# A change to a kernel

A Trainium2 kernel in raw Bass. Each change is traced through the code before it is run; then its result is given, and at the end why.

## The inputs

From the reference program:

~~~python
kernel_name = 'mk_gnn_resnorm_d4_gnn_r32_2d9e6f'
~~~

The reference program's inputs, by name, type and shape:

~~~text
x: float32 [50000, 48]
src: int32 [50000]
dst: int32 [50000]
edge_attr_40: float32 [50000, 40]
edge_weight: float32 [50000]
edge_weight1: float32 [50000, 1]
node_type_119: int32 [50000]
node_vec: float32 [50000]
L1_gnn_W1: float32 [48, 40]
L1_gnn_b1: float32 [48]
L1_gnn_W2: float32 [48, 48]
L1_gnn_b2: float32 [48]
L1_gnn_emb: float32 [119, 32]
L1_gnn_adaptW: float32 [32, 32]
L1_gnn_gamma: float32 [48]
L1_gnn_beta: float32 [48]
L2_gnn_W: float32 [48, 48]
L2_gnn_b: float32 [48]
L3_gnn_W: float32 [48, 48]
L3_gnn_b: float32 [48]
L3_gnn_gamma: float32 [48]
L3_gnn_beta: float32 [48]
~~~

## The kernel

This version passes the check below. Parts that the changes do not touch are left out, as marked.

~~~python
import concourse.bass as bass
from concourse import mybir
from contextlib import ExitStack
F32 = mybir.dt.float32
I32 = mybir.dt.int32
BF16 = mybir.dt.bfloat16
FP16 = mybir.dt.float16
ALU = mybir.AluOpType
ACT = mybir.ActivationFunctionType
AX = mybir.AxisListType
P = 128
N = 50000
H = 48
GE = 32
R = 40
NEL = 119
T = 392
FULL = N // P
REST = N - FULL * P
U = 8
IT = T // U
Q = 4
W = 4
SEGS = [(0, 17, 2), (17, 34, 3), (34, IT, 4)]
TA = T + W
C0 = H + 1
C1 = H + 2
K0 = H + GE
K1 = H + GE + 1
TABLES = 4
CH = 14
NC = T // CH
BIG = 2.0 ** 120
KEY = 2.0 ** 100
PARTS = 3
EPS = 1e-5
AW = 6568
PI = 3.141592653589793
class Tally:
    def __init__(self, sem):
        self.sem, self.base, self.per, self.it, self.k = sem, 0, 0, 0, 0
    def value(self):
        return self.base + self.k + (self.it * self.per if self.per else 0)
    def add(self, ins, n=1):
        ins.then_inc(self.sem, n)
        self.k += n
        return self.value()
    def turn(self, it, per):
        if not self.per:
            self.base += self.k
        self.it, self.per, self.k = it, per, 0
    def close(self, turns):
        self.base += turns * self.per
        self.per, self.it, self.k = 0, 0, 0
class Own:
    def __init__(self, eng, sem):
        self.eng, self.sem, self.k = eng, sem, 0
    def value(self):
        return self.k
    def add(self, ins):
        ins.then_inc(self.sem, 1)
        self.k += 1
        return self.k
    def renew(self):
        if self.k:
            self.eng.wait_ge(self.sem, self.k)
            self.eng.sem_clear(self.sem)
            self.k = 0
def is_reg(v):
    return not isinstance(v, int)
def wait(eng, sem, v):
    if is_reg(v) or v > 0:
        eng.wait_ge(sem, v)
def turns(eng, n, body):
    body(0)
    with eng.Fori(1, n - 1) as i:
        body(i)
    body(n - 1)
def together(*chains):
    live = list(chains)
    while live:
        live = [c for c in live if next(c, live) is not live]
def segments(eng, body):
    for n, (a, b, w) in enumerate(SEGS):
        body(a, w, w)
        with eng.Fori(a + 1, b - 1) as i:
            body(i, w, w)
        body(b - 1, w, SEGS[n + 1][2] if n + 1 < len(SEGS) else None)
def build(nc, x, src, dst, attr, ew, ew1, ntype, nvec, W1, b1, W2, b2, emb, adaptW, gamma, beta,
          L2W, L2b, L3W, L3b, L3g, L3be, out):
    ctx = ExitStack()
    with ctx:
        def sb(name, shape, dt=F32):
            return ctx.enter_context(nc.sbuf_tensor(name, shape, dt))
        def sem(name):
            return ctx.enter_context(nc.semaphore(name))
        def dram(name, shape, dt=F32):
            return nc.dram_tensor(name, shape, dt, kind="Internal").ap()
# ... lines 99 to 101 left out
        tab3 = dram("tab3", (P * T, PARTS * H), BF16)
        aggs = [dram(f"agg{k}", (P * T + P, C1)) for k in range(TABLES)]
        rows_d = [dram(f"rows{a}", (T * P,)) for a in range(3)]
        srcemb = dram("srcemb", (P, T * GE))
# ... lines 106 to 110 left out
        X = sb("X", [P, T, H])
        ACC = sb("ACC", [P, TA * C0])
# ... lines 113 to 138 left out
        EU = wsm[0:NEL, 192:256]
# ... lines 140 to 150 left out
        RI = ACC[:, 0:1024].bitcast(I32).rearrange("p (a b e) -> p a b e", a=2, b=4)
        RF = ACC[:, 1024:3584].rearrange("p (a b e) -> p a b e", a=5, b=4)
# ... lines 153 to 157 left out
        def cut(n):
            nonlocal o
            o += n
            assert o <= AW, o
            return A1[:, o - n:o]
# ... lines 163 to 168 left out
        NS = 5
# ... lines 170 to 186 left out
        junk1 = prod[0][:, 0:P]
        zero = cut(U * C1)
        att = [ACC[:, 160 * s:160 * s + 160].rearrange("p (k c) -> p k c", k=Q) for s in range(2)]
        vse = [ACC[:, 320 + 128 * s:448 + 128 * s].rearrange("p (k c) -> p k c", k=Q) for s in range(2)]
        attT = [ACC[0:R, 600 + 512 * s:1112 + 512 * s] for s in range(2)]
        hid = [ACC[0:H + 1, 1700 + 512 * s:2212 + 512 * s] for s in range(2)]
        msg = [ACC[:, 2800 + 200 * s:3000 + 200 * s].rearrange("p (k c) -> p k c", k=Q) for s in range(2)]
        osum = [ACC[:, 3200 + 200 * s:3400 + 200 * s].rearrange("p (k c) -> p k c", k=Q) for s in range(2)]
        eqm = [ACC[:, 3600 + 512 * s:4112 + 512 * s].rearrange("p (k c) -> p k c", k=Q) for s in range(2)]
        uv = ACC[:, 4700:4828].rearrange("p (k c) -> p k c", k=Q)
        m1 = ACC[:, 4900:5092].rearrange("p (k c) -> p k c", k=Q)
# ... lines 198 to 203 left out
        NCOL = CH * H
# ... lines 205 to 209 left out
        sqrs = [sbuf_, ubuf]
        sums = [small, [A1[:, 5100 + 16 * a:5100 + 16 * a + CH] for a in range(8)]]
        mean0 = [A1[:, NCOL * a:NCOL * (a + 1)] for a in (4, 5)]
        exps0 = [A1[:, NCOL * a:NCOL * (a + 1)] for a in (6, 7)]
# ... lines 214 to 219 left out
        psum = ctx.enter_context(nc.psum_tensor("psum", [P, 8, 512], F32))
        CR = 52
        states = dram("states", (P * T + P, CR))
        statev = states[0:P * T, :].rearrange("(p j) c -> p (j c)", p=P)
        RA = A1[:, U * K1:U * K1 + 2800]
# ... lines 225 to 231 left out
        r_go, r_zero, r_init, r_ld, r_use, r_pl, r_x, r_ix, r_st, r_q, r_bk, r_lm, r_ex, r_w, r_mm, r_df, r_dx, \
            r_new, r_sc, r_dv, r_mf, r_mx = (sem("r_" + n) for n in (
                "go", "zero", "init", "ld", "use", "pl", "x", "ix", "st", "q", "bk", "lm", "ex", "w", "mm", "df",
                "dx", "new", "sc", "dv", "mf", "mx"))
        s_const = sem("s_const")
# ... lines 237 to 263 left out
        s_al = [sem(f"s_al{g}") for g in range(2)]
        s_at, s_ac, s_hd, s_si, s_gt, s_ms, s_eq, s_os, s_oc, s_sx, s_rs = (sem(n) for n in (
            "s_at", "s_ac", "s_hd", "s_si", "s_gt", "s_ms", "s_eq", "s_os", "s_oc", "s_sx", "s_rs"))
        s_sc = [sem(f"s_sc{k}") for k in range(U)]
        s_ld = [sem(f"s_ld{g}") for g in range(2)]
# ... lines 269 to 288 left out
        def in2(j):
            return is_reg(j) or 0 <= j < IT
        def pipeline(eng, body):
            for i in range(-2, 3):
                body(i)
            with eng.Fori(0, (IT - 5) // 2) as q:
                body(q * 2 + 3)
                body(q * 2 + 4)
            for i in range(IT - 2, IT + 2):
                body(i)
        block = ctx.enter_context(nc.Block())
        @block.sync
        def _(sp):
# ... lines 302 to 340 left out
            def load_z(m, s):
                n = min(U * P, N - U * P * (IT - 1)) if (not is_reg(m) and m == IT - 1) else U * P
                wait(sp, s_zo, m - 1)
                sp.dma_start(zb[s][:, 0:n], ntype[bass.ds(m * (U * P), n)].partition_broadcast(NEL)).then_inc(s_zl[s], 16)
            def store_z(m, s):
                sp.wait_ge(s_ze, m * 1 + 1)
                sp.wait_ge(s_zx, m * 1 + 1)
                sp.dma_start(tab0v[:, bass.ds(m * U, U), :], st0[s]).then_inc(s_zs[s], 16)
                sp.dma_start(tab1v[:, bass.ds(m * U, U), H:K1], stu[s]).then_inc(s_zs[s], 16)
# ... lines 350 to 361 left out
            def rows0(it):
                for g in range(2):
                    n = it * 2 + g
                    wait(sp, s_rdone, n - 1)
                    wait(sp, s_key, n * Q - Q)
                    for to, a in ((drow[g], 0), (lrow[g], 2)):
                        sp.dma_start(to, rows_d[a][bass.ds(n * (Q * P), Q * P)].partition_broadcast(P)).then_inc(s_rl[g], 16)
            def side0(it):
                for g in range(2):
                    for k in range(Q):
                        sp.wait_ge(s_ga[g * Q + k], it * 16 + 16)
                    sp.dma_start(srcemb[:, bass.ds(it * (U * GE) + g * Q * GE, Q * GE)].rearrange("p (k c) -> p k c", k=Q),
                                 gat[:, g * Q:(g + 1) * Q, H:K0]).then_inc(s_vs[g], 16)
                for k in range(TABLES):
                    sp.dma_start(aggv[k][:, bass.ds(it * (U * C1), U * C1)], zero[:, :]).then_inc(s_zero, 16)
            sp.wait_ge(s_rowd, 96)
            sp.wait_ge(s_acz, 1)
            for k in range(TABLES):
                sp.dma_start(aggs[k][P * T:P * T + P, :], zero[:, 0:C1]).then_inc(s_zero, 16)
            rows0(0)
            with sp.Fori(0, IT - 1) as it:
# ... lines 383 to 386 left out
            def out0(c):
                sp.wait_ge(s_n0, c * 1 + 1)
                sp.dma_start(tab1v[:, bass.ds(c * CH, CH), 0:H], X[:, bass.ds(c * CH, CH), :]).then_inc(s_t1, 16)
# ... lines 390 to 407 left out
            with sp.Fori(1, IT - 1) as it:
                load1(it)
            load1(IT - 1, True)
            for k in range(U):
                sp.wait_ge(s_sc[k], 16 * IT)
            def load_a(c, s):
                wait(sp, s_agg, c - 1)
                for k in range(TABLES):
                    sp.dma_start(aload[s][k], aggv[k][:, bass.ds(c * (CH * C1), CH * C1)]).then_inc(s_ld[s], 16)
            def store_a(c, s):
                sp.wait_ge(s_n1, c * 1 + 1)
                sp.dma_start(tab2v[:, bass.ds(c * CH, CH), :], stg[s].rearrange("p j b c -> p j (b c)")).then_inc(s_t2[s], 16)
# ... lines 420 to 429 left out
            def out2(it):
                sp.wait_ge(s_n2, it * 1 + 1)
                sp.dma_start(tab3v[:, bass.ds(it * U, U), :], stg[0][:, 0:U].rearrange("p j b c -> p j (b c)")).then_inc(s_t3, 16)
            turns(sp, IT, out2)
            residual(2)
            def out3(c):
                sp.wait_ge(s_n3, c * 1 + 1)
                sp.dma_start(out[bass.ds(c * (CH * P), CH * P), :].rearrange("(j p) c -> p j c", p=P),
                             X[:, bass.ds(c * CH, CH), :]).then_inc(s_out, 16)
# ... lines 439 to 447 left out
        def _(pool):
            own = Tally(s_pl)
            def link(ins):
                pool.wait_ge(s_pl, own.add(ins))
            def tick(v):
                if is_reg(v):
                    pool.sem_inc(s_tick)
# ... lines 455 to 458 left out
            link(pool.affine_select(out=tril[:, :], in_=tril[:, :], compare_op=ALU.is_gt, fill=0.0,
                                    base=0, pattern=[[-1, P]], channel_multiplier=1))
            link(pool.iota(iota[:, :], [[1, W * P]], base=0, channel_multiplier=0, allow_small_or_imprecise_dtypes=True))
            link(pool.iota(pcol[:, 6:7], [[1, 1]], base=0, channel_multiplier=1, allow_small_or_imprecise_dtypes=True))
            link(pool.iota(trash, [[1, 1]], base=P * T, channel_multiplier=1, allow_small_or_imprecise_dtypes=True))
            pool.memset(ones[:, :], 1.0).then_inc(s_const, 1)
            def gathers(table, to, index, it, g, free):
                free()
                pool.tensor_copy(idx[:, g, :], index[:, bass.ds(it * U + g * Q, Q)]).then_inc(s_pl, 1)
                own.k += 1
                pool.wait_ge(s_pl, own.value())
                tick(it)
                for k in range(Q):
                    pool.indirect_dma_start(to(g * Q + k), None, table[:, :],
                                            bass.IndirectOffsetOnAxis(ap=idx[:, g, k:k + 1], axis=0)).then_inc(s_ga[g * Q + k], 16)
# ... lines 474 to 488 left out
                        pool.indirect_dma_start(to, None, table[:, :],
                                                bass.IndirectOffsetOnAxis(ap=idx[:, 0, 0:1], axis=0)).then_inc(r_x, 16)
                        pool.wait_ge(r_ix, n + 1)
                        tick(i)
                        pool.indirect_dma_start(rst, None, states[:, :],
                                                bass.IndirectOffsetOnAxis(ap=idx[:, 1, 0:1], axis=0)).then_inc(r_st, 16)
                        pool.wait_ge(r_new, n + 1)
                        tick(i)
                        pool.indirect_dma_start(states[:, :], bass.IndirectOffsetOnAxis(ap=idxs[:, 0, 0:1], axis=0),
                                                rnew, None).then_inc(r_sc, 16)
                    turns(pool, T, body)
            pool.wait_ge(s_prep, 1)
            pool.wait_ge(s_zs[0], 32 * (IT // 2 + 1))
            pool.wait_ge(s_zs[1], 32 * (IT // 2))
            def free0(it, g):
                n = it * 2 + g
                if is_reg(it) or it > 0:
                    pool.wait_ge(s_vs[g], it * 16)
                    pool.wait_ge(s_sc0, n * 4 - 4)
                    for k in range(Q):
                        pool.wait_ge(s_ga[g * Q + k], it * 16)
                    tick(it)
            def body0(it):
                own.turn(it, 2)
                for g in range(2):
                    gathers(tab0, lambda k: gat[:, k, 0:K0], gsrc, it, g, lambda: free0(it, g))
            turns(pool, IT, body0)
            own.close(IT)
            residual(0, tab0)
            pool.wait_ge(s_t1, 16 * NC)
            pool.wait_ge(s_zero, 16 * TABLES * (IT + 1))
            def free1(it, g):
                n = it * 2 + g
                if is_reg(it) or it > 0:
                    pool.wait_ge(s_ms, n * 1 - 1)
                    for k in range(Q):
                        pool.wait_ge(s_ga[g * Q + k], it * 16 + 16 * IT)
                    tick(it)
            def scatter(it, g):
                n = it * 2 + g
                pool.wait_ge(s_oc, n * 1 + 1)
                pool.wait_ge(s_sx, n * 1 + 1)
                for k in range(Q):
                    wait(pool, s_sc[(1 - g) * Q + k], it * 16 + 16 * g)
                tick(it)
                for k in range(Q):
                    pool.indirect_dma_start(aggs[k][:, :], bass.IndirectOffsetOnAxis(ap=idxs[:, g, k:k + 1], axis=0),
                                            osum[g][:, k, :], None, compute_op=ALU.add).then_inc(s_sc[g * Q + k], 16)
            def body1(it, last=False):
                own.turn(it, 2)
                own.k = 1
                gathers(tab1, lambda k: gat[:, k, :], gdst, it, 1, lambda: free1(it, 1))
                scatter(it, 0)
                if not last:
                    own.turn(it + 1, 2)
                    gathers(tab1, lambda k: gat[:, k, :], gdst, it + 1, 0, lambda: free1(it + 1, 0))
                scatter(it, 1)
            own.turn(0, 2)
            gathers(tab1, lambda k: gat[:, k, :], gdst, 0, 0, lambda: None)
            body1(0)
            with pool.Fori(1, IT - 1) as it:
                body1(it)
            body1(IT - 1, True)
            own.close(IT)
            for layer in range(2):
                if layer == 0:
                    pool.wait_ge(s_t2[0], 16 * (NC // 2))
                    pool.wait_ge(s_t2[1], 16 * (NC // 2))
                else:
                    pool.wait_ge(s_t3, 16 * IT)
                def free2(it, g):
                    n = it * 2 + g
                    if is_reg(it) or it > 0:
                        pool.wait_ge(s_mm2[layer], n * 1 - 1)
                        for k in range(Q):
                            pool.wait_ge(s_ga[g * Q + k], it * 16 + 16 * IT * (2 + layer))
                        tick(it)
                def body2(it):
                    own.turn(it, 2)
                    for g in range(2):
                        gathers((tab2, tab3)[layer], lambda k: gatb[:, k].rearrange("p b c -> p (b c)"), gsrc, it, g, lambda: free2(it, g))
                turns(pool, IT, body2)
                own.close(IT)
                residual(1 + layer, (tab2, tab3)[layer])
        @block.scalar
        def _(act):
            def tick(v):
                if is_reg(v):
                    act.sem_inc(s_tick)
            def emb_out(m, s):
                act.wait_ge(s_zm, m * 1 + 1)
                if is_reg(m) or m > 1:
                    act.wait_ge(s_zs[s], 16 * (m - s))
                ps = psum[:, s, :].rearrange("p (t c) -> p t c", c=2 * GE)
                act.copy(st0[s][:, :, H:K0], ps[:, :, 0:GE])
                act.copy(stu[s][:, :, 0:GE], ps[:, :, GE:2 * GE]).then_inc(s_ze, 1)
            emb_out(0, 0)
            emb_out(1, 1)
# ... lines 587 to 598 left out
                    def body(i):
                        act.wait_ge(r_lm, i + 1)
                        act.activation(rw[:, H:H + 1], rc[6], ACT.Exp).then_inc(r_ex, 1)
                        act.wait_ge(r_df, i + 1)
                        act.activation(rd2, rd2, ACT.Exp).then_inc(r_dx, 1)
                    turns(act, T, body)
                    def merge(c):
                        act.wait_ge(r_mf, c + 1)
                        act.activation(rdf, rdf, ACT.Exp).then_inc(r_mx, 1)
                    turns(act, NC, merge)
            def keys0(it, g):
                n = it * 2 + g
                act.wait_ge(s_rl[g], it * 32 + 32)
                wait(act, s_rdone, n - 1)
                tick(it)
                for k in range(Q):
                    act.activation(keyd[g][:, k, :], drow[g][:, k * P:(k + 1) * P], ACT.Abs,
                                   bias=dcol[:, bass.ds(it * U + g * Q + k, 1)], scale=KEY).then_inc(s_key, 1)
            def factors0(it, g, W):
                act.wait_ge(s_df, it * 2 + g + 1)
                d = dif[:, g, :, 0:Q * W]
                n = (it * 2 + g) * 3
                act.activation(d[:, 1], d[:, 0], ACT.Relu).then_inc(s_dx, 1)
                act.wait_ge(s_dx, n + 1)
                act.activation(d[:, 0], d[:, 0], ACT.Relu, scale=-1.0).then_inc(s_dx, 1)
                act.wait_ge(s_dx, n + 2)
                act.activation(d, d, ACT.Exp, scale=-1.0).then_inc(s_dx, 1)
            def group0(it, g, W, after):
# ... lines 627 to 636 left out
                wait(act, s_mm, n - 1)
                act.copy(wpar[:, g * Q:(g + 1) * Q, 0, :], wrow[:, g * Q:(g + 1) * Q, :]).then_inc(s_hi, 1)
                if g:
                    factors0(it, 0, W)
# ... lines 641 to 645 left out
            def body0(it, w, after):
                before[0] = next((SEGS[n - 1][2] for n, (a, _, _) in enumerate(SEGS) if n and not is_reg(it) and a == it), None)
                group0(it, 0, w, after)
                group0(it, 1, w, after)
# ... lines 650 to 652 left out
            factors0(IT - 1, 1, SEGS[-1][2])
            residual(0)
            def norm(y, sq, sm, c, n=CH):
                act.wait_ge(s_cen, c + 1)
                act.activation(sq[:, 0:n * H], y[:, 0:n * H], ACT.Square).then_inc(s_sq, 1)
                act.wait_ge(s_var, c + 1)
                act.activation(sm[2][:, 0:n], sm[1][:, 0:n], ACT.Sqrt, bias=epsc, scale=1.0 / H).then_inc(s_std, 1)
            def nodes0(q, exps=True, norms=True):
                for s in range(2 if exps else 0):
                    c = q * 2 + s
                    act.wait_ge(s_y0, c + 1)
                    act.activation(exps0[s], mean0[s], ACT.Relu, scale=-1.0).then_inc(s_e0, 1)
                    act.wait_ge(s_e0, c * 2 + 1)
                    act.activation(exps0[s], exps0[s], ACT.Exp, scale=-1.0).then_inc(s_e0, 1)
                if norms:
                    norms2(q * 2 - 2, q * 2 - 1, sums0)
            def norms2(a, b, sums=sums):
                act.wait_ge(s_cen, a + 1)
                act.activation(sqrs[0], rows_[0], ACT.Square).then_inc(s_sq, 1)
                act.wait_ge(s_cen, b + 1)
                act.activation(sqrs[1], rows_[1], ACT.Square).then_inc(s_sq, 1)
                for sm, c in zip(sums, (a, b)):
                    act.wait_ge(s_var, c + 1)
                    act.activation(sm[2], sm[1], ACT.Sqrt, bias=epsc, scale=1.0 / H).then_inc(s_std, 1)
            nodes0(0, norms=False)
            with act.Fori(1, NC // 2) as q:
                nodes0(q)
            nodes0(NC // 2, exps=False)
            asked = Tally(s_ask)
            asked.base = 1
            def answer(o_, i_, f, **kw):
                asked.k += 1
                act.wait_ge(s_ask, asked.value())
                act.activation(o_, i_, f, **kw).then_inc(s_ans, 1)
            def group1(it, g):
                n = it * 2 + g
                act.wait_ge(s_at, n * 1 + 1)
                act.copy(attT[g], psum[0:R, g, :]).then_inc(s_ac, 1)
                act.wait_ge(s_hd, n * 1 + 1)
                act.activation(hid[g][0:H, :], psum[0:H, 2 + g, :], ACT.Silu, bias=b1c).then_inc(s_si, 1)
                act.wait_ge(s_os, n * 1 + 1)
                if is_reg(it) or it > 0:
                    for k in range(Q):
                        act.wait_ge(s_sc[g * Q + k], it * 16)
                act.copy(osum[g], psum[:, 6 + g, 0:Q * C1].rearrange("p (k c) -> p k c", k=Q)).then_inc(s_oc, 1)
            def body1(it):
                group1(it, 0)
                group1(it, 1)
            act.wait_ge(s_acz, 2)
            turns(act, IT, body1)
            def nodes1(q):
                c = q * 2
                for s in range(2):
                    act.wait_ge(s_deg, c + s + 1)
                    act.activation(sums[s][5], sums[s][4], ACT.Sqrt).then_inc(s_dst, 1)
                norms2(c * 2 + NC, c * 2 + NC + 1)
                norms2(c * 2 + NC + 2, c * 2 + NC + 3)
                for s in range(2):
                    act.wait_ge(s_pa, c + s + 1)
                    if is_reg(q) or q > 0:
                        act.wait_ge(s_t2[s], q * 16)
                    act.copy(stg[s][:, :, 0, :], v3(rows_[s])).then_inc(s_pb, 1)
                for s in range(2):
                    act.wait_ge(s_pc, c + s + 1)
                    act.copy(stg[s][:, :, 1, :], v3(rows_[s])).then_inc(s_pd, 1)
            def v3(b, n=CH):
                return b[:, 0:n * H].rearrange("p (j c) -> p j c", c=H)
            turns(act, NC // 2, nodes1)
            residual(1)
            answer(cj, tbuf[:, 0:T], ACT.Sqrt)
            answer(smax[:, 0:T], tbuf[:, 0:T], ACT.Sqrt)
            asked.base, asked.k = asked.base + asked.k, 0
            def nodes2(i):
                js = bass.ds((i - 2) * U, U)
                if in2(i - 2):
                    act.wait_ge(s_pa, i + NC - 1)
                    wait(act, s_t3, (i - 2) * 16)
                    tick(i)
                    act.copy(stg[0][:, 0:U, 0, :], acc[:, js, :]).then_inc(s_pb, 1)
                if in2(i + 1):
                    act.wait_ge(s_ntp, i + 2)
                    wait(act, s_nmm, i + 1)
                    act.copy(hT[0:2 * H, :], psum[0:2 * H, 0, :]).then_inc(s_ncp, 1)
                if in2(i - 2):
                    act.wait_ge(s_pc, i + NC - 1)
                    act.copy(stg[0][:, 0:U, 1, :], v3(pbuf, U)).then_inc(s_pd, 1)
                if in2(i - 1):
                    act.wait_ge(s_ntp2, i)
                    wait(act, s_nmm2, i - 1)
                    act.copy(hT2, psum[0:2 * H, 2, :]).then_inc(s_ncp2, 1)
                if in2(i):
                    norm(n2buf, sbuf_, sums[0], i + 3 * NC, U)
                    act.wait_ge(s_na2, i + 1)
                    tick(i)
                    act.copy(X[:, bass.ds(i * U, U), :], v3(x2buf, U)).then_inc(s_nx, 1)
            pipeline(act, nodes2)
            def squares3(q):
                for s in range(2):
                    c = q * 2 + s
                    act.wait_ge(s_bs, c + 1 + NC)
                    if is_reg(q) or q > 0:
                        act.wait_ge(s_bm, c - 1 + NC)
                    tick(c)
                    act.activation(v3(sqrs[s]), acc[:, bass.ds(c * CH, CH), :], ACT.Square).then_inc(s_bq, 1)
            turns(act, NC // 2, squares3)
            answer(ybuf[:, 0:H], tbuf[:, 0:H], ACT.Sqrt, bias=epsc, scale=1.0 / N)
            def nodes3(q):
                norms2(q * 2 + 3 * NC + IT, q * 2 + 3 * NC + IT + 1)
            turns(act, NC // 2, nodes3)
        @block.tensor
        def _(pe):
            tile = [slice(k * P, (k + 1) * P) for k in range(U)]
            def tick(v):
                if is_reg(v):
                    pe.sem_inc(s_tick)
            def residual(r):
                pe.wait_ge(s_flag, 3)
                more = pe.value_load(flag[0:1, 0:1], min_val=0, max_val=T * P)
                with pe.If(more > 0):
                    def body(i):
                        n = i + T * r
                        pe.wait_ge(r_q, n + 1)
                        tick(i)
                        mm = pe.matmul(psum[:, 0, 0:P], ones[:, :], rdk, start=True, stop=True)
                        if r == 0:
                            mm = pe.matmul(psum[:, 0, P:2 * P], ones[:, :], rdl, start=True, stop=True)
                        mm.then_inc(r_bk, 1)
                        pe.wait_ge(r_w, n + 1)
                        tick(i)
                        pe.matmul(psum[:, 1, 0:CR - 2], req, rw[:, 0:CR - 2], start=True, stop=True).then_inc(r_mm, 1)
                    turns(pe, T, body)
            pe.wait_ge(s_const, 1)
# ... lines 785 to 791 left out
            pe.wait_ge(s_cp, 1)
            pe.matmul(psum[0:NEL, 0, 0:GE], embT, adT, start=True, stop=True).then_inc(s_tp, 1)
            pe.wait_ge(s_rowf, 1)
            for a in range(5):
# ... lines 796 to 800 left out
            pe.wait_ge(s_flag, 1)
            pe.matmul(psum[:, 6, 0:T], ones[0:1, :], tmpc[0:1, :], start=True, stop=True).then_inc(s_bb, 1)
            pe.wait_ge(s_flag, 2)
            pe.transpose(psum[0:1, 7, 0:P], flagr[:, :], ident[:, :]).then_inc(s_bb, 1)
            def emb_mm(m, s):
                pe.wait_ge(s_zo, m * 1 + 1)
                wait(pe, s_ze, m - 1)
                for k in range(U):
                    mm = pe.matmul(psum[:, s, k * 2 * GE:(k + 1) * 2 * GE], zoh[s][:, tile[k]], EU, start=True, stop=True)
                mm.then_inc(s_zm, 1)
            emb_mm(0, 0)
            emb_mm(1, 1)
            with pe.Fori(1, IT // 2) as q:
                emb_mm(q * 2, 0)
                emb_mm(q * 2 + 1, 1)
            emb_mm(IT - 1, 0)
            def group0(it, g, W):
                n = it * 2 + g
                wait(pe, s_cmb, n - 1)
                pe.wait_ge(s_oh, n * Q + Q)
                pe.wait_ge(s_edge, n * 1 + 1)
                for k in range(Q):
                    for w in range(W):
                        at = (k * W + w) * NS
                        pe.matmul(psum[:, 4 + g, at:at + NS], oneh[:, g * Q + k, tile[w]], wst[:, g * Q + k, 0:NS],
                                  start=True, stop=True)
                pe.wait_ge(s_par, n * 1 + 1)
                for k in range(Q):
                    for w in range(W):
                        at = ((k % 2) * W + w) * C0
                        for b in range(PARTS):
                            mm = pe.matmul(psum[:, 2 * g + k // 2, at:at + C0], oneh[:, g * Q + k, tile[w]],
                                           wpar[:, g * Q + k, b, :], start=b == 0, stop=b == PARTS - 1)
                mm.then_inc(s_mm, 1)
            def body0(it, w, _):
                group0(it, 0, w)
                group0(it, 1, w)
            segments(pe, body0)
            residual(0)
            def group1(it, g):
                n = it * 2 + g
                pe.wait_ge(s_al[g], it * 48 + 48 if is_reg(it) or it < IT - 1 or g == 0 else it * 48 + 64)
                wait(pe, s_ac, n - 1)
                tick(it)
                for k in range(Q):
                    t = pe.transpose(psum[0:R, g, tile[k]], att[g][:, k, :], ident[:, :])
                t.then_inc(s_at, 1)
                pe.wait_ge(s_ac, n * 1 + 1)
                wait(pe, s_si, n - 1)
                tick(it)
                pe.matmul(psum[0:H, 2 + g, :], W1T, attT[g], start=True, stop=True).then_inc(s_hd, 1)
                pe.wait_ge(s_si, n * 1 + 1)
                wait(pe, s_ms, n - 1)
                for k in range(Q):
                    mm = pe.matmul(psum[:, 4 + g, k * H:(k + 1) * H], hid[g][:, tile[k]], W2T, start=True, stop=True)
                mm.then_inc(s_gt, 1)
                pe.wait_ge(s_ms, n * 1 + 1)
                pe.wait_ge(s_eq, n * 1 + 1)
                wait(pe, s_oc, n - 1)
                for k in range(Q):
                    mm = pe.matmul(psum[:, 6 + g, k * C1:(k + 1) * C1], eqm[g][:, k, :], msg[g][:, k, :], start=True, stop=True)
                mm.then_inc(s_os, 1)
            def body1(it):
                group1(it, 0)
                group1(it, 1)
            pe.wait_ge(s_acz, 2)
            turns(pe, IT, body1)
            def sum1(q):
                for s in range(2):
                    pe.wait_ge(s_ld[s], q * 64 + 64)
                    if is_reg(q) or q > 0:
                        pe.wait_ge(s_sum, q * 2 + s - 1)
                    tick(q)
                    for h in range(2):
                        half = slice(h * CH // 2 * C1, (h + 1) * CH // 2 * C1)
                        for k in range(TABLES):
                            mm = pe.matmul(psum[:, 2 * s + h, 0:CH // 2 * C1], ident[:, :], aload[s][k][:, half],
                                           start=k == 0, stop=k == TABLES - 1)
                    mm.then_inc(s_agg, 1)
            turns(pe, NC // 2, sum1)
            for layer in range(2):
                def group2(it, g, W):
                    n = it * 2 + g
                    wait(pe, s_cm2[layer], n - 1)
                    for k in range(Q):
                        pe.wait_ge(s_oh2[layer], it * U + g * Q + k + 1)
                        pe.wait_ge(s_ga[g * Q + k], it * 16 + 16 + 16 * IT * (2 + layer))
                        for w in range(W):
                            at = ((k % 2) * W + w) * C0
                            if layer == 0:
                                pe.matmul(psum[:, 2 * g + k // 2, at + H:at + C0], oneh[:, g * Q + k, tile[w]],
                                          oneb[:, 0:1], start=True, stop=True)
                            for b in range(PARTS):
                                mm = pe.matmul(psum[:, 2 * g + k // 2, at:at + H], oneh[:, g * Q + k, tile[w]],
                                               gatb[:, g * Q + k, b, :], start=b == 0, stop=b == PARTS - 1)
                    mm.then_inc(s_mm2[layer], 1)
                def body2(it, w, _):
                    group2(it, 0, w)
                    group2(it, 1, w)
                segments(pe, body2)
                residual(1 + layer)
                if layer:
                    break
                def flip(buf, bank, done):
                    for k in range(U // 2):
                        t = pe.transpose(psum[0:2 * H, bank, tile[k]], buf[:, 2 * k * H:2 * (k + 1) * H], ident[:, :])
                    t.then_inc(done, 1)
                def times(to, wgt, bank, done):
                    for k in range(U // 2):
                        mm = pe.matmul(psum[:, bank, 2 * k * H:2 * (k + 1) * H], to[:, tile[k]], wgt, start=True, stop=True)
                    mm.then_inc(done, 1)
                def nodes2(i):
                    if in2(i + 1):
# ... lines 914 to 932 left out
            def colsum(bank, c, rows, first=False, last=False):
                for h in range(2):
                    mm = pe.matmul(psum[:, bank, 0:NCOL // 2], ones[:, :], rows(h), start=first and h == 0,
                                   stop=last and h == 1)
                return mm
            def sums3(c):
                pe.wait_ge(s_bs, c + 1)
                tick(c)
                colsum(0, c, lambda h: acc[:, bass.ds(c * CH + h * (CH // 2), CH // 2), :],
                       not is_reg(c) and c == 0, not is_reg(c) and c == NC - 1).then_inc(s_bm, 1)
            turns(pe, NC, sums3)
            def squares3(q):
                for s in range(2):
                    c = q * 2 + s
                    pe.wait_ge(s_bq, c + 1)
                    colsum(1, c, lambda h: sqrs[s][:, h * NCOL // 2:(h + 1) * NCOL // 2],
                           not is_reg(c) and c == 0, not is_reg(c) and c == NC - 1).then_inc(s_bm, 1)
            turns(pe, NC // 2, squares3)
        @block.vector
        def _(dve):
            own = Own(dve, s_dv)
            V = nc.vector
            def link(ins):
                dve.wait_ge(s_dv, own.add(ins))
            def note(ins):
                own.add(ins)
            def tick(v):
                if is_reg(v):
                    dve.sem_inc(s_tick)
            def sync():
                dve.wait_ge(s_dv, own.value())
# ... lines 964 to 1060 left out
                    def link(ins):
                        dve.wait_ge(r_dv, mine.add(ins))
# ... lines 1063 to 1151 left out
            def bases(i, n):
                _, js = nc.values_load_multi_w_load_instructions(
                    base[0:1, bass.ds(i, n)], engines=[mybir.EngineType.DVE], min_val=0, max_val=T - 1,
                    skip_runtime_bounds_check_because="the preparation clamps the nodes that they come from to 0 .. N - 1")
                return list(js)
            def need(v):
                dve.wait_ge(s_dv, v)
            def onehot0(it, g, k, W):
                i = it * U + g * Q + k
                V.tensor_scalar(oneh[:, g * Q + k, 0:W * P], iota[:, 0:W * P], relc[:, bass.ds(i, 1)], None,
                                ALU.is_equal).then_inc(s_oh, 1)
            def maximum0(it, g, k):
                i = it * U + g * Q + k
                dve.wait_ge(s_key, i + 1)
                tick(it)
                return own.add(V.tensor_tensor_reduce(
                    out=junk[:, k, :], in0=lrow[g][:, k * P:(k + 1) * P], in1=keyd[g][:, k, :], scale=1.0,
                    scalar=-BIG, op0=ALU.subtract, op1=ALU.max, accum_out=mloc[:, g, k:k + 1]))
# ... lines 1170 to 1278 left out
            def body0(it, w, after):
                first = not is_reg(it) and it == 0
                own.renew()
                if first:
                    before = None
                else:
                    bw = w if is_reg(it) else next((SEGS[n - 1][2] for n, (a, _, _) in enumerate(SEGS) if n and a == it), w)
                    before = (it - 1, 1, bw)
                js = bases(it * U - Q, 2 * Q) if before else [None] * Q + bases(0, Q)
                step0(it, 0, w, (it, 1, w), before, js[0:Q])
                step0(it, 1, w, (it + 1, 0, after) if after else None, (it, 0, w), js[Q:2 * Q])
                own.renew()
# ... lines 1291 to 1328 left out
            def v3(b, n=CH):
                return b[:, 0:n * H].rearrange("p (j c) -> p j c", c=H)
            def bc(v, n=CH):
                return v[:, 0:n].unsqueeze(2).to_broadcast([P, n, H])
            def vec(v, n=CH):
                return v.unsqueeze(1).to_broadcast([P, n, H])
            ans = Tally(s_ans)
            ans.base = 1
            def ask(ins):
                ins.then_inc(s_ask, 1)
                ans.k += 1
                dve.wait_ge(s_ans, ans.value())
# ... lines 1341 to 1361 left out
            def step(ins):
                return own.add(ins)
# ... lines 1364 to 1376 left out
                v = step(V.scalar_tensor_tensor(v3(u), v3(u), -1.0, X[:, js, :], ALU.add, ALU.add))
                yield
                need(v)
                while norm_done and norm_done[0] < 2:
                    yield
                need(v)
                step(V.scalar_tensor_tensor(rows_[s], y, 0.0, u, ALU.max, ALU.add))
            def norm0(c, s, norm_done):
                yield from norm(rows_[s], sqrs[s], sums0[s], X[:, bass.ds(c * CH, CH), :], c)
                dve.sem_inc(s_n0)
                norm_done[0] += 1
            def nodes0(q, elu=True, norms=True):
                done = [0]
                if not norms:
                    together(elu0(0, 0, None), elu0(1, 1, None))
                elif elu:
                    together(elu0(q * 2, 0, done), elu0(q * 2 + 1, 1, done),
                             norm0(q * 2 - 2, 0, done), norm0(q * 2 - 1, 1, done))
                else:
                    together(norm0(q * 2 - 2, 0, done), norm0(q * 2 - 1, 1, done))
                own.renew()
            for g in range(2):
                dve.wait_ge(s_vs[g], 16 * IT)
            dve.wait_ge(s_zero, 16 * TABLES * (IT + 1))
            nodes0(0, norms=False)
            with dve.Fori(1, NC // 2) as q:
                nodes0(q)
            nodes0(NC // 2, elu=False)
            link(V.tensor_scalar(dtra, gsrc[:, :], trash, None, ALU.subtract))
            note(V.scalar_tensor_tensor(dtra, scol, 0.0, dtra, ALU.is_ge, ALU.mult))
            note(V.memset(hid[0], 1.0))
            note(V.memset(hid[1], 1.0))
            for g in range(2):
                note(V.memset(msg[g][:, :, H + 1], 1.0))
            sync()
            dve.sem_inc(s_acz)
            def group1(it, g):
                n = it * 2 + g
                sl = [slice(k * P, (k + 1) * P) for k in range(Q)]
                dve.wait_ge(s_al[g], it * 48 + 48 if is_reg(it) or it < IT - 1 or g == 0 else it * 48 + 64)
                wait(dve, s_os, n - 1)
                for k in range(Q):
                    i = it * U + g * Q + k
                    note(V.tensor_scalar(eqm[g][:, k, :], drow[g][:, sl[k]], scol[:, bass.ds(i, 1)], None, ALU.is_equal))
                sync()
                dve.sem_inc(s_eq)
                for k in range(Q):
                    link(V.tensor_tensor_reduce(out=junk1, in0=eqm[g][:, k, :], in1=tril[:, :], scale=1.0, scalar=0.0,
                                                op0=ALU.mult, op1=ALU.add, accum_out=rank[:, g, k:k + 1]))
                link(V.scalar_tensor_tensor(idf, rank[:, g, :], 0.0, dtra[:, bass.ds(it * U + g * Q, Q)], ALU.is_equal, ALU.mult))
                if is_reg(it) or it > 0:
                    for k in range(Q):
                        dve.wait_ge(s_sc[g * Q + k], it * 16)
                V.tensor_scalar(idxs[:, g, :], idf, trash, None, ALU.add).then_inc(s_sx, 1)
                gg = gat[:, g * Q:(g + 1) * Q, :]
                for k in range(Q):
                    dve.wait_ge(s_ga[g * Q + k], it * 16 + 16 + 16 * IT)
                if is_reg(it):
                    dve.sem_inc(s_tick)
                note(V.tensor_tensor(qmu, ecol[:, bass.ds(it * U + g * Q, Q)], gg[:, :, H + GE], ALU.mult))
                link(V.tensor_tensor(uv, gg[:, :, H:H + GE], vse[g], ALU.mult))
                link(V.tensor_reduce(adp, uv, AX.X, ALU.add))
                dve.sem_inc(s_rs)
                dve.wait_ge(s_gt, n * 1 + 1)
                link(V.tensor_tensor(m1, psum[:, 4 + g, 0:Q * H].rearrange("p (k c) -> p k c", k=Q),
                                     adp.unsqueeze(2).to_broadcast([P, Q, H]), ALU.add))
                link(V.tensor_tensor(m2, m1, gg[:, :, 0:H], ALU.mult))
                note(V.tensor_copy(msg[g][:, :, H], gg[:, :, H + GE]))
                link(V.tensor_tensor(msg[g][:, :, 0:H], m2, qmu.unsqueeze(2).to_broadcast([P, Q, H]), ALU.mult))
                dve.sem_inc(s_ms)
            def body1(it):
                own.renew()
                group1(it, 0)
                group1(it, 1)
                own.renew()
            turns(dve, IT, body1)
            def chain1(q, s):
                c = q * 2 + s
                y, sq, sm = rows_[s], sqrs[s], sums[s]
                js = bass.ds(c * CH, CH)
                t = psum[:, 2 * s:2 * s + 2, 0:CH // 2 * C1].rearrange("p h (j c) -> p h j c", c=C1)
                def halves(v):
                    return v.rearrange("p (h j) -> p h j", h=2)
# ... lines 1460 to 1495 left out
            def nodes1(q):
                own.renew()
                together(chain1(q, 0), chain1(q, 1))
                own.renew()
# ... lines 1500 to 1503 left out
            def edges(layer):
                def produce(it, g, W):
                    n = it * 2 + g
                    if is_reg(it) or it > 0:
                        dve.wait_ge(s_mm2[layer], n * 1 - 1)
                    for k in range(Q):
                        i = it * U + g * Q + k
                        V.tensor_scalar(oneh[:, g * Q + k, 0:W * P], iota[:, 0:W * P], relc[:, bass.ds(i, 1)], None,
                                        ALU.is_equal).then_inc(s_oh2[layer], 1)
                def combine(it, g, W, js):
                    n = it * 2 + g
                    dve.wait_ge(s_mm2[layer], n * 1 + 1)
                    for k in range(Q):
                        C = C0 if layer == 0 else H
                        a = acc0[:, bass.ds(js[k], W), 0:C]
                        at = (k % 2) * W * C0
                        ps = psum[:, 2 * g + k // 2, at:at + W * C0].rearrange("p (w c) -> p w c", c=C0)[:, :, 0:C]
                        link(V.tensor_tensor(a, a, ps, ALU.add))
                    dve.sem_inc(s_cm2[layer])
                def body(it, w, after):
                    own.renew()
                    produce(it, 1, w)
                    js = bases(it * U, U)
                    combine(it, 0, w, js[0:Q])
                    if after is not None:
                        produce(it + 1, 0, after)
                    combine(it, 1, w, js[Q:U])
                    own.renew()
# ... lines 1532 to 1543 left out
            def rows2(j):
                js = bass.ds(j * U, U)
                y, z = v3(r2buf, U), v3(zbuf2, U)
                v = step(V.tensor_scalar(sums[1][7][:, 0:U], acc0[:, js, H], 0.0, None, ALU.is_equal))
                yield
                need(v)
                v = step(V.tensor_tensor(z, X[:, js, :], bc(sums[1][7], U), ALU.mult))
                yield
                wait(dve, s_ntp, j)
# ... lines 1553 to 1573 left out
            def norm2(j):
# ... lines 1575 to 1582 left out
                dve.sem_inc(s_nrd)
                yield from norm(n2buf, sbuf_, sums[0], v3(x2buf, U), j + 3 * NC, U,
                                free=lambda: wait(dve, s_ntp2, j))
                dve.sem_inc(s_na2)
            def nodes2(i):
                together(*([norm2(i)] if in2(i) else []), *([table3(i - 2)] if in2(i - 2) else []),
                         *([rows2(i + 2)] if in2(i + 2) else []))
                own.renew()
# ... lines 1591 to 1594 left out
            def zero3(c, v):
                need(v)
                if not is_reg(c) and c == NC - 1:
                    note(V.tensor_scalar(acc[:, FULL, :], acc[:, FULL, :], valid, None, ALU.mult))
                    link(V.memset(acc[:, FULL + 1:T, :], 0.0))
                dve.sem_inc(s_bs)
            def scale3(c):
                a = acc[:, bass.ds(c * CH, CH), :]
                v = step(V.tensor_tensor(a, a, bc(smax[:, bass.ds(c * CH, CH)]), ALU.mult))
                yield
                need(v)
                v = step(V.tensor_tensor(a, a, vec(vecs[2]), ALU.add))
                yield
                zero3(c, v)
            def center3(c):
                a = acc[:, bass.ds(c * CH, CH), :]
                v = step(V.tensor_tensor(a, a, vec(mean3), ALU.subtract))
                yield
                zero3(c, v)
            def pairs3(chain):
                own.renew()
                with dve.Fori(0, NC // 2 - 1) as q:
                    together(chain(q * 2), chain(q * 2 + 1))
                    own.renew()
                together(chain(NC - 2), chain(NC - 1))
# ... lines 1620 to 1628 left out
            def chain3(c, s):
# ... lines 1630 to 1640 left out
                need(v)
                yield from norm(rows_[s], sqrs[s], sums[s], X[:, js, :], c + 3 * NC + IT)
                dve.sem_inc(s_n3)
            def nodes3(q):
                own.renew()
                together(chain3(q * 2, 0), chain3(q * 2 + 1, 1))
                own.renew()
            turns(dve, NC // 2, nodes3)
_INS = ['x', 'src', 'dst', 'edge_attr_40', 'edge_weight', 'edge_weight1', 'node_type_119', 'node_vec',
        'L1_gnn_W1', 'L1_gnn_b1', 'L1_gnn_W2', 'L1_gnn_b2', 'L1_gnn_emb', 'L1_gnn_adaptW', 'L1_gnn_gamma',
        'L1_gnn_beta', 'L2_gnn_W', 'L2_gnn_b', 'L3_gnn_W', 'L3_gnn_b', 'L3_gnn_gamma', 'L3_gnn_beta']
def kernel(**inputs):
# ... lines 1653 to 1658 left out
    for name in _INS:
        a = _np.ascontiguousarray(inputs[name])
        arrays[f"in_{name}_dram"] = a
        args.append(nc.dram_tensor(f"in_{name}_dram", a.shape, _mybir.dt.from_np(a.dtype), kind="ExternalInput").ap())
    args.append(nc.dram_tensor("out_0_dram", (N, H), F32, kind="ExternalOutput").ap())
# ... lines 1664 to 1667 left out
~~~

## The check

Each version is built for the chip and then run in the instruction-level simulator with its race detector on. The run must end, and the outputs must be finite and agree with the reference within bounds. A version can fail by a data race, a semaphore race, a deadlock, NaN or inf, wrong values, a read of memory that it has not written, or a refusal by the build. The simulator fills memory that was never written with NaN and refuses most reads of bytes that still belong to an earlier tile.

## Change 1, to the kernel above

~~~diff
--- before.py
+++ after.py
@@ -526,12 +526,15 @@
                     tick(it)
             def scatter(it, g):
                 n = it * 2 + g
-                pool.wait_ge(s_oc, n * 1 + 1)
+                pool.wait_ge(s_oc, n * 2 + 1)
                 pool.wait_ge(s_sx, n * 1 + 1)
                 for k in range(Q):
                     wait(pool, s_sc[(1 - g) * Q + k], it * 16 + 16 * g)
                 tick(it)
                 for k in range(Q):
+                    if k == Q // 2:
+                        pool.wait_ge(s_oc, n * 2 + 2)
+                        tick(it)
                     pool.indirect_dma_start(aggs[k][:, :], bass.IndirectOffsetOnAxis(ap=idxs[:, g, k:k + 1], axis=0),
                                             osum[g][:, k, :], None, compute_op=ALU.add).then_inc(s_sc[g * Q + k], 16)
             def body1(it, last=False):
@@ -690,11 +693,15 @@
                 act.copy(attT[g], psum[0:R, g, :]).then_inc(s_ac, 1)
                 act.wait_ge(s_hd, n * 1 + 1)
                 act.activation(hid[g][0:H, :], psum[0:H, 2 + g, :], ACT.Silu, bias=b1c).then_inc(s_si, 1)
-                act.wait_ge(s_os, n * 1 + 1)
+                act.wait_ge(s_os, n * 2 + 1)
                 if is_reg(it) or it > 0:
                     for k in range(Q):
                         act.wait_ge(s_sc[g * Q + k], it * 16)
-                act.copy(osum[g], psum[:, 6 + g, 0:Q * C1].rearrange("p (k c) -> p k c", k=Q)).then_inc(s_oc, 1)
+                for h in range(2):
+                    if h:
+                        act.wait_ge(s_os, n * 2 + 2)
+                    act.copy(osum[g][:, h * (Q // 2):(h + 1) * (Q // 2)], psum[:, 6 * (1 - h) + g, 0:Q // 2 * C1].rearrange(
+                        "p (k c) -> p k c", k=Q // 2)).then_inc(s_oc, 1)
             def body1(it):
                 group1(it, 0)
                 group1(it, 1)
@@ -841,6 +848,7 @@
                 n = it * 2 + g
                 pe.wait_ge(s_al[g], it * 48 + 48 if is_reg(it) or it < IT - 1 or g == 0 else it * 48 + 64)
                 wait(pe, s_ac, n - 1)
+                wait(pe, s_oc, n * 2 - 2)
                 tick(it)
                 for k in range(Q):
                     t = pe.transpose(psum[0:R, g, tile[k]], att[g][:, k, :], ident[:, :])
@@ -856,10 +864,11 @@
                 mm.then_inc(s_gt, 1)
                 pe.wait_ge(s_ms, n * 1 + 1)
                 pe.wait_ge(s_eq, n * 1 + 1)
-                wait(pe, s_oc, n - 1)
                 for k in range(Q):
-                    mm = pe.matmul(psum[:, 6 + g, k * C1:(k + 1) * C1], eqm[g][:, k, :], msg[g][:, k, :], start=True, stop=True)
-                mm.then_inc(s_os, 1)
+                    h, at = k // 2, k % 2 * C1
+                    mm = pe.matmul(psum[:, 6 * (1 - h) + g, at:at + C1], eqm[g][:, k, :], msg[g][:, k, :], start=True, stop=True)
+                    if k % 2:
+                        mm.then_inc(s_os, 1)
             def body1(it):
                 group1(it, 0)
                 group1(it, 1)
@@ -1414,7 +1423,7 @@
                 n = it * 2 + g
                 sl = [slice(k * P, (k + 1) * P) for k in range(Q)]
                 dve.wait_ge(s_al[g], it * 48 + 48 if is_reg(it) or it < IT - 1 or g == 0 else it * 48 + 64)
-                wait(dve, s_os, n - 1)
+                wait(dve, s_os, n * 2 - 2)
                 for k in range(Q):
                     i = it * U + g * Q + k
                     note(V.tensor_scalar(eqm[g][:, k, :], drow[g][:, sl[k]], scol[:, bass.ds(i, 1)], None, ALU.is_equal))
~~~

### Trace

1. The hunks, in order.
- Pool `scatter`: `s_oc` waits become `n*2+1` before the first two scatters and `n*2+2` before `k == 2`, with one more `tick`.
- Act `group1`: two `s_os` waits; one copy becomes two, half 0 from bank `6+g`, half 1 from bank `g`, columns 0:100, into `osum[g][:, 0:2]` and `[:, 2:4]`; `s_oc` rises by 2 per group.
- PE `group1` top: new `wait(pe, s_oc, n*2-2)` before the transposes into bank `g`.
- PE `group1` end: `wait(pe, s_oc, n-1)` removed; k = 0, 1 write bank `6+g`, k = 2, 3 write bank `g`; `s_os` rises at k = 1 and k = 3.
- DVE `group1`: the `s_os` wait becomes `n*2-2`.

2. Counts. n = 2·it + g runs 0..97 (IT = 392/8 = 49). After group m has finished, `s_os` = `s_oc` = 2m+2. The old threshold `n-1` meant group n−2 finished; 2(n−2)+2 = 2n−2 is the new threshold. For n = 0, 1 it is −2 and 0, which `wait` skips; n = 2 gives 2, n = 50 gives 98, n = 97 gives 192. Both semaphores end at 196. In the printed lines `s_os` and `s_oc` appear only in the changed places; `load1` is partly left out.

3. Shapes and operands. C1 = 50; `at` is 0 or 50. Matmul outputs are [128, 50] fp32 inside one bank. For g = 0 the banks are 6 and 0, for g = 1 they are 7 and 1. The copy source `psum[:, bank, 0:100]` as (k=2, c=50) matches `osum[g][:, 0:2]`, shape [128, 2, 50]. ScalarE may read PSUM. k = 2 lands at bank g columns 0:50 and is copied to `osum[g][:, 2]`, k = 3 at 50:100 to `osum[g][:, 3]`, so the mapping is kept. Each matmul has `start=True, stop=True`; the Trainium skill, "PSUM — Partial Sum Buffer", states that a first matmul clears bits and not data, so k = 3 leaves the k = 2 result readable.

4. Does the new write into bank g meet the read of the transposed attributes there? Act reads `act.copy(attT[g], psum[0:R, g, :]).then_inc(s_ac, 1)`. PE runs `pe.wait_ge(s_ac, n * 1 + 1)` earlier in the same group, before the W1 matmul and hence before k = 2, 3. For n = 0 it needs 1, for n = 97 it needs 98, one increment per group on completion of the copy. That wait closes it.

5. Do the next transposes into bank g overwrite half 1 before Act copies it? Group n transposes into bank g; the last reader is the h = 1 copy of group n−2. `wait(pe, s_oc, n * 2 - 2)` now stands before them. For n = 2 the value 2 comes from both copies of group 0. Could group 1's copies fill that count? They need `s_os` ≥ 3, which PE has already given by then, but Act issues them after group 0's copies, and `act.wait_ge(s_hd, ...)` and the other waits lie between. The same page says ScalarE's queue is strict FIFO; it gives an issue order, and the old `n-1` threshold leaned on the identical counting. The stronger link: all increments come from one engine, one at a time, from copies in queue order. Within a group a waiter on `n*2+1` takes the first copy's increment, emitted before the second copy's. The Trainium skill does not say outright that two activations complete in order, but the passing kernel's `s_key` and `s_oh` counts are the printed form of one-engine counters, and the threshold `2n-2` needs only the full group count.

6. The removed wait guarded bank `6+g` against group n−2's copy. The new wait at the top of the group demands 2n−2, covering that h = 0 copy, and PE passes it earlier in program order. Bank `6+g` stays guarded.

7. Bank conflict between Act's h = 0 copy and PE's k = 2, 3. After `s_os` = 2n+1 Act reads bank `6+g` while PE writes bank `g`: different banks, which is the point of the split. The increment sits on the k = 1 matmul; "TensorE: Matmul & The Clock Gate" in the Trainium skill states matmuls end in program order, so k = 0 is done as well. The h = 1 copy waits for `n*2+2`, the k = 3 matmul. During it PE works on group n+1: banks 1−g, 3−g, 5−g, 7−g, then 1−g again; none equals g. For g = 0 these are 1, 3, 5, 7; for g = 1 they are 0, 2, 4, 6.

8. `osum[g]` writes against the previous scatters. The four `act.wait_ge(s_sc[g * Q + k], it * 16)` come before both copies, unchanged. Reads: scatters k = 0, 1 follow `s_oc` ≥ 2n+1 and read half 0; k = 2, 3 follow 2n+2 and read half 1. The DMA of half 0 runs beside the Act write of half 1 on disjoint columns (100 floats each). The four scatters go to separate `aggs[k]`, and the `s_sc[(1-g)*Q+k]` waits still come first.

9. DVE overwrites `eqm[g]` after `s_os` ≥ 2n−2, the k = 3 matmul of group n−2, the last reader; `msg[g]` is written later in the same group. With n = 3 the value is 4, PE's second increment of group 1. The order is as before.

10. Deadlock? PE at group n now needs Act's copies of n−2 at the top. They need `s_os` from PE group n−2 (done) and `s_sc[g]` at 16·(it−1), the scatters of group n−4. Pool's order is scatter(n−4), gather(n−2), scatter(n−3), gather(n−1), scatter(n−2). Those earlier steps need `s_oc` of n−4, `s_sx`, and `s_ms` of earlier groups, all produced without PE group n. The pool's mid-loop wait on `2n+2` needs the k = 3 matmul, which needs from the pool gather(n) and the scatters of earlier groups, all issued before scatter(n). The cycle does not form.

11. Register waits. In the `Fori` turns the PE wait is followed by the existing `tick(it)`, and the new pool wait gets its own. On Act, `wait_ge(s_os, n*2+2)` is followed at once by a copy, the form of `act.wait_ge(s_hd, n * 1 + 1)`.

12. The phase edge. `sum1` writes banks 0..3, and banks 0 and 1 are now read by the last h = 1 copies (groups 96, 97). `sum1` waits on `s_ld[s]`; `load_a` follows `sp.wait_ge(s_sc[k], 16 * IT)` for all eight k; scatters k = 2, 3 follow `s_oc` ≥ 194 and 196. The chain orders the copies before `sum1`. On entry banks 0 and 1 were already written by the transposes, behind `pe.wait_ge(s_acz, 2)`, and the new writes come behind the same wait.

13. Weighing. Every threshold doubles consistently, no bank is shared without order, and the arithmetic is unchanged. The riskiest new access is the reuse of bank g by k = 2, 3, closed on one side by `pe.wait_ge(s_ac, n * 1 + 1)` and on the other by `wait(pe, s_oc, n * 2 - 2)`. The forecast is a pass.

Verdict before the run: it passes the check (chance of passing: 88 in 100).

### Result

The version passed the check.

## Why change 1 passed

A near version failed with a data race:

~~~text
PsumBankConflict: PSUM bank conflict (core 0): Activation READ(psum) and the earlier PE WRITE(psum) both use PSUM bank 6, partitions 0-31, and nothing orders them: the earlier instruction is PE instruction #5074 and engine Activation is only synchronized with PE instructions through #5072.
Prior Instruction I-4188 :  PE Matmult out=[dt.float32@psum_set+3222:[[4096, 128], [1, 50]]] in=[dt.float32@ACC_set+2950:[[19404, 128], [1, 50]], dt.float32@ACC_set+3984:[[19404, 128], [1, 128]]] start_tensor_calc=True stop_tensor_calc=True tile_size=(128, 128) tile_position=(0, 0)  update:S[s_os]++1
[cut]
~~~

From that version to this one:

~~~diff
--- before.py
+++ after.py
@@ -698,8 +698,9 @@
                     for k in range(Q):
                         act.wait_ge(s_sc[g * Q + k], it * 16)
-                sums = psum[:, 6 + g, 0:Q * C1].rearrange("p (k c) -> p k c", k=Q)
-                act.copy(osum[g][:, 0:Q // 2], sums[:, 0:Q // 2]).then_inc(s_oc, 1)
-                act.wait_ge(s_os, n * 2 + 2)
-                act.copy(osum[g][:, Q // 2:Q], sums[:, Q // 2:Q]).then_inc(s_oc, 1)
+                for h in range(2):
+                    if h:
+                        act.wait_ge(s_os, n * 2 + 2)
+                    act.copy(osum[g][:, h * (Q // 2):(h + 1) * (Q // 2)], psum[:, 6 * (1 - h) + g, 0:Q // 2 * C1].rearrange(
+                        "p (k c) -> p k c", k=Q // 2)).then_inc(s_oc, 1)
             def body1(it):
                 group1(it, 0)
@@ -848,4 +849,5 @@
                 pe.wait_ge(s_al[g], it * 48 + 48 if is_reg(it) or it < IT - 1 or g == 0 else it * 48 + 64)
                 wait(pe, s_ac, n - 1)
+                wait(pe, s_oc, n * 2 - 2)
                 tick(it)
                 for k in range(Q):
@@ -863,7 +865,7 @@
                 pe.wait_ge(s_ms, n * 1 + 1)
                 pe.wait_ge(s_eq, n * 1 + 1)
-                wait(pe, s_oc, n * 2 - 2)
                 for k in range(Q):
-                    mm = pe.matmul(psum[:, 6 + g, k * C1:(k + 1) * C1], eqm[g][:, k, :], msg[g][:, k, :], start=True, stop=True)
+                    h, at = k // 2, k % 2 * C1
+                    mm = pe.matmul(psum[:, 6 * (1 - h) + g, at:at + C1], eqm[g][:, k, :], msg[g][:, k, :], start=True, stop=True)
                     if k % 2:
                         mm.then_inc(s_os, 1)
~~~

The change lets Act copy out half of the sums while PE still writes the other half. The easiest place to break is the PSUM bank that both touch at that moment. The Trainium skill, "PSUM — Partial Sum Buffer", states that two engines collide on one bank and quadrant even at different columns. The line that keeps it right is `psum[:, 6 * (1 - h) + g, at:at + C1]`: k = 0, 1 go to bank `6 + g`, k = 2, 3 to bank `g`.

The near version kept all four in bank `6 + g`. Its message names bank 6 (g = 0) and a matmul at `psum_set+3222` with `update:S[s_os]++1`. 3222 = 6·512 + 150, the k = 3 output; Act was synchronized only through #5072, two before #5074, which fits k = 1. The reader's line is cut from the message, but the second-half copy waits for `n * 2 + 2`, the k = 3 matmul itself, so the reader is the first-half copy after `act.wait_ge(s_os, n * 2 + 1)`. In the original kernel `s_os` rose only after all four matmuls.

Reusing bank `g` is closed by `pe.wait_ge(s_ac, n * 1 + 1)` before the write and by `wait(pe, s_oc, n * 2 - 2)`, moved ahead of the next transposes; no run shown combines the reuse of bank `g` with that wait in its old place. The pass is a simulator result only.

The trace in hindsight. Step 7 decided it, with steps 4 and 5 closing the reuse of bank `g`. Step 5 left open whether two ScalarE copies complete in queue order and leaned partly on the passing kernel's counters; the pass shows the race detector accepts that counting and settles nothing for the chip. Step 2 noted that `load1` is partly left out. Step 12 took `load_a` as the producer of `s_ld` after the `s_sc` waits, but the call site is left out; the pass supports that order.

To carry over. When a group of matmuls is split so that an engine reads the first half from PSUM early, check that the remaining matmuls write a different bank, since disjoint columns do not separate them. For a borrowed bank, find a wait on its earlier reader before the new write and a wait on the new reader before its next writer.
